# A change to a kernel

A Trainium2 kernel in Tile for eight cores. Each change is traced through the code before it is run; then its result is given, and at the end why.

## The reference

~~~python
import numpy as np
import jax
import jax.numpy as jnp
def _softmax(x, axis=-1):
    return jax.nn.softmax(x, axis=axis)
def _gelu(x):
    return jax.nn.gelu(x, approximate=True)
def _silu(x):
    return jax.nn.silu(x)
def _sigmoid(x):
    return jax.nn.sigmoid(x)
def _layernorm(x, axis=-1, eps=1e-5):
    m = jnp.mean(x, axis=axis, keepdims=True)
    v = jnp.var(x, axis=axis, keepdims=True)
    return (x - m) / jnp.sqrt(v + eps)
def _scatter_add(tgt, idx, src, axis=0):
    return tgt.at[idx].add(src)
def _segment_sum(src, seg, n):
    return jax.ops.segment_sum(src, seg, n)
kernel_name = 'mk_adj_preln_d1_adj_128_a03a24'
def setup_float32(seed: int = 0):
    np.random.seed(seed)
    _w = jnp.asarray
    def _rec_inputs():
        import jax
        import jax.numpy as jnp
        _gk = jax.random.key(0)
        x = -0.000929 + 1 * jax.random.normal(jax.random.fold_in(_gk, 1), (8192, 128), jnp.float32)
        _a = jax.random.bernoulli(jax.random.fold_in(_gk, 2), 0.000976562, (8192, 8192))
        _a = jnp.logical_or(_a, jnp.eye(8192, dtype=bool))
        _af = _a.astype(jnp.float32)
        _af = _af * jax.random.uniform(jax.random.fold_in(_gk, 3), (8192, 8192), jnp.float32, 0.05, 1e+09)
        adj = _af
        return x, adj
    x, adj = _rec_inputs()
    def _L0_gnn_setup():
        import jax, jax.numpy as jnp
        import numpy as np
        N, F_IN, F_OUT, H = (8192, 128, 128, 4)
        NEG = -1000000000.0
        key = jax.random.key(0)
        k1, k2, k3, k4, k5 = jax.random.split(key, 5)
        x = jax.random.normal(k1, (N, F_IN), dtype=jnp.float32)
        edge = jax.random.uniform(k2, (N, N)) < 0.05
        mask = jnp.where(edge, 0.0, NEG).astype(jnp.float32)
        def xavier(k, shape, fan_in, fan_out):
            lim = float(np.sqrt(6.0 / (fan_in + fan_out)))
            return jax.random.uniform(k, shape, minval=-lim, maxval=lim, dtype=jnp.float32)
        W = xavier(k3, (H, F_IN, F_OUT), F_IN, F_OUT)
        a_src = xavier(k4, (H, F_OUT), F_OUT, 1)
        a_tgt = xavier(k5, (H, F_OUT), F_OUT, 1)
        return {'x': x, 'mask': mask, 'W': W, 'a_src': a_src, 'a_tgt': a_tgt}
    _L0_gnn_all = _L0_gnn_setup()
    _L0_gnn_in = {k: v for k, v in _L0_gnn_all.items() if k in ('W', 'a_src', 'a_tgt', )}
    del _L0_gnn_all
    return {
        "x": x,
        "adj": adj,
        "L0_gnn_W": _L0_gnn_in["W"],
        "L0_gnn_a_src": _L0_gnn_in["a_src"],
        "L0_gnn_a_tgt": _L0_gnn_in["a_tgt"],
    }
def reference_float32(x, adj, L0_gnn_W, L0_gnn_a_src, L0_gnn_a_tgt):
    import jax
    import jax.numpy as jnp
    def _L0_gnn_ref(x, mask, W, a_src, a_tgt):
        import jax, jax.numpy as jnp
        import numpy as np
        N, F_IN, F_OUT, H = (8192, 128, 128, 4)
        NEG = -1000000000.0
        proj = jnp.einsum('nf,hfo->hno', x, W)
        s_src = jnp.einsum('hno,ho->hn', proj, a_src)
        s_tgt = jnp.einsum('hno,ho->hn', proj, a_tgt)
        scores = jax.nn.leaky_relu(s_src[:, :, None] + s_tgt[:, None, :], negative_slope=0.2)
        attn = jax.nn.softmax(mask[None, :, :] + scores, axis=1)
        vals = jnp.einsum('hij,hjo->hio', attn, proj)
        vals = vals + x[None, :, :]
        vals = jax.nn.elu(vals)
        return vals.mean(axis=0)
    h = jnp.maximum(_layernorm(x, axis=-1), 0.0)
    x = x + _L0_gnn_ref(h, adj, L0_gnn_W, L0_gnn_a_src, L0_gnn_a_tgt)
    return x
_drawn_inputs = setup_float32
def setup_float32(seed=0):
    import zlib
    import numpy as np
    out = dict(_drawn_inputs(seed))
    spreads = {}
    factors = {}
    for name, (base, spread) in spreads.items():
        noise = np.random.default_rng([zlib.crc32(name.encode()), seed]).standard_normal(out[name].shape)
        drawn = base * np.exp(spread * noise) if base else spread * noise
        out[name] = jnp.asarray(drawn.astype(out[name].dtype))
    for name, factor in factors.items():
        out[name] = (out[name] * factor).astype(out[name].dtype)
    return out
def setup_inputs():
    return {k: jnp.asarray(v).astype(jnp.bfloat16) for k, v in setup_float32(0).items()}
def reference(**inputs):
    out = reference_float32(**{k: v.astype(jnp.float32) for k, v in inputs.items()})
    return jax.tree.map(lambda v: v.astype(jnp.bfloat16), out)
~~~

## The kernel

This version passes the check below.

~~~python
from contextlib import ExitStack
from concourse import mybir, masks
import concourse.bass as bass
from concourse.kernels.custom_comms.mesh import tile_mesh_allgather_device
dt = mybir.dt
AF = mybir.ActivationFunctionType
ALU = mybir.AluOpType
AX = mybir.AxisListType
GROUPS = [list(range(8))]
NC = 8
RT = 8
H = 4
BW = 112
SW = 64
def input_shard_spec():
    rows = ("core_a", "core_b", "hbm")
    return {"x": (rows, None), "adj": (rows, None)}
SIZES = ((8,) * 8, (16,) * 4, (16,) * 4, (16, 16, 16, 8, 4, 4))
SEND = 3
RECV = 8
NMAX = 16
BIG = 6.0e4
KINDS = ("PQVQPQVQVQPQVQQV", "VPVVVQVPVVVVVPVV")
def kind(h, j):
    return KINDS[min(h, 1)][j % 16]
def kernel(tc, ins, outs):
    nc = tc.nc
    f32, bf, f16 = dt.float32, dt.bfloat16, dt.float16
    x, adj = ins["x"], ins["adj"]
    Wd, asd, atd = ins["L0_gnn_W"], ins["L0_gnn_a_src"], ins["L0_gnn_a_tgt"]
    out = outs[0]
    with (
        tc.sbuf_pool(name="const", bufs=1) as cp,
        tc.sbuf_pool(name="work", bufs=2) as wp,
        tc.psum_pool(name="xps", bufs=3) as xp,
        tc.psum_pool(name="accps", bufs=1) as accp,
        ExitStack() as stack,
    ):
        prostack = ExitStack()
        pr = prostack.enter_context(tc.sbuf_pool(name="pro", bufs=1))
        xj = pr.tile([128, RT, 128], bf, name="xj")
        xo = cp.tile([128, RT, 128], bf, name="xo")
        wsb = cp.tile([128, H, 128], bf, name="wsb")
        abc = pr.tile([128, 2 * H, 128], bf, name="abc")
        nc.sync.dma_start(out=xj[:], in_=x[:, :].rearrange("(b p) f -> p b f", p=128))
        nc.scalar.dma_start(out=wsb[:], in_=Wd[:, :, :].rearrange("h f o -> f h o"))
        nc.scalar.dma_start(out=abc[:, 0:H, :], in_=asd[:, :].unsqueeze(0).to_broadcast([128, H, 128]))
        nc.scalar.dma_start(out=abc[:, H:2 * H, :], in_=atd[:, :].unsqueeze(0).to_broadcast([128, H, 128]))
        nc.sync.dma_start(out=xo[:], in_=x[:, :].rearrange("(p b) f -> p b f", p=128))
        adjt = [cp.tile([128, 10, 1024], bf, name=f"adj{k}") for k in range(2)]
        def load_adj(g):
            t = adjt[g % 2]
            c = g % NC
            cols = slice(c * 1024, c * 1024 + 1024)
            for hf in range(2):
                r0 = hf * 512
                nc.sync.dma_start(
                    out=t[0:BW, hf * 5:hf * 5 + 4, :],
                    in_=adj[r0:r0 + 448, cols].rearrange("(b p) j -> p b j", p=BW),
                )
                nc.sync.dma_start(out=t[0:SW, hf * 5 + 4, :], in_=adj[r0 + 448:r0 + 512, cols])
            return t
        idf = pr.tile([128, 128], f32, name="idf")
        idb = cp.tile([128, 128], bf, name="idb")
        idh = cp.tile([128, 128], f16, name="idh")
        ones = pr.tile([128, 128], f32, name="ones")
        masks.make_identity(nc, idf[:])
        nc.vector.tensor_copy(out=idb[:], in_=idf[:])
        nc.vector.tensor_copy(out=idh[:], in_=idf[:])
        nc.vector.memset(ones[:], 1.0)
        onesb = pr.tile([1, 1024], bf, name="onesb")
        nc.vector.memset(onesb[:], 1.0)
        for k in range(2):
            nc.scalar.dma_start(out=adjt[k][BW:BW + 1, :, :], in_=onesb[:].unsqueeze(1).to_broadcast([1, 10, 1024]))
            for q in (4, 9):
                nc.scalar.dma_start(out=adjt[k][SW:SW + 1, q, :], in_=onesb[:])
        aug = cp.tile([128, H, 2, 512], bf, name="aug")
        nc.gpsimd.memset(aug[:], 0.0)
        nc.gpsimd.tensor_copy(
            out=aug[0:BW, :, :, 0:448].rearrange("p h s (b k) -> p (h s) b k", b=4),
            in_=idb[0:BW, 0:BW].unsqueeze(1).unsqueeze(1).to_broadcast([BW, 2 * H, 4, BW]),
        )
        nc.gpsimd.tensor_copy(
            out=aug[0:SW, :, :, 448:512].rearrange("p h s k -> p (h s) k"),
            in_=idb[0:SW, 0:SW].unsqueeze(1).to_broadcast([SW, 2 * H, SW]),
        )
        hpay = cp.tile([128, 1024], bf, name="hpay")
        stpay = cp.tile([128, 64], f32, name="stpay")
        pay0 = hpay[:]
        bst = pr.tile([128, RT, 6], f32, name="bst")
        mv = pr.tile([128, RT, 2], f32, name="mv")
        rstd = pr.tile([128, RT], f32, name="rstd")
        hn = pr.tile([128, RT, 128], bf, name="hn")
        for b in range(RT):
            nc.vector.bn_stats(out=bst[:, b, :], in_=xj[:, b, :])
        for b in range(RT):
            nc.vector.bn_aggr(out=mv[:, b, :], in_=bst[:, b, :])
        nc.vector.tensor_scalar(out=rstd[:], in0=mv[:, :, 1], scalar1=1e-5, scalar2=None, op0=ALU.add)
        nc.scalar.activation(rstd[:], rstd[:], AF.Sqrt)
        nc.vector.reciprocal(out=rstd[:], in_=rstd[:])
        warm = pr.tile([128, 1], f32, name="warm")
        nc.scalar.activation(warm[:], rstd[:, 0:1], AF.Exp, scale=0.0)
        for b in range(RT):
            nc.vector.tensor_scalar(out=hn[:, b, :], in0=xj[:, b, :], scalar1=mv[:, b, 0:1], scalar2=rstd[:, b:b + 1], op0=ALU.subtract, op1=ALU.mult)
        nc.vector.tensor_scalar(out=pay0, in0=hn[:].rearrange("p b f -> p (b f)"), scalar1=0.0, scalar2=None, op0=ALU.max)
        prod = pr.tile([128, H, 128], f32, name="prod")
        wst = pr.tile([128, 2 * H], f32, name="wst")
        wstb = pr.tile([128, 2 * H], bf, name="wstb")
        for k in range(2):
            nc.vector.tensor_tensor(out=prod[:], in0=wsb[:], in1=abc[:, k * H:(k + 1) * H, :], op=ALU.mult)
            nc.vector.tensor_reduce(out=wst[:, k * H:(k + 1) * H], in_=prod[:], op=ALU.add, axis=AX.X)
        nc.vector.tensor_copy(out=wstb[:], in_=wst[:])
        wrep = cp.tile([128, H, 128], bf, name="wrep")
        nc.vector.tensor_copy(out=wrep[:], in_=wst[:, 0:H].unsqueeze(2).to_broadcast([128, H, 128]))
        hT = cp.tile([128, 1024], bf, name="hT")
        hTp = xp.tile([128, 1024], bf, name="X")
        for b in range(RT):
            nc.tensor.transpose(hTp[:, b * 128:b * 128 + 128], pay0[:, b * 128:b * 128 + 128], idb[:])
        nc.vector.tensor_copy(out=hT[:], in_=hTp[:])
        stp = xp.tile([128, RT, 2 * H], f32, name="X")
        for b in range(RT):
            nc.tensor.matmul(stp[:, b, :], hT[:, b * 128:b * 128 + 128], wstb[:], start=(b == 0), stop=True, skip_group_check=True)
        nc.vector.tensor_copy(out=stpay[:], in_=stp[:].rearrange("p b k -> p (b k)"))
        all0 = cp.tile([128, NC, 1024], bf, name="all0")
        allst = cp.tile([128, NC, 64], f32, name="allst")
        tile_mesh_allgather_device(tc, allst[:], stpay[:], "R p f -> S p R f", replica_groups=GROUPS, stream="st")
        tile_mesh_allgather_device(tc, all0[:], hpay[:], "R p f -> S p R f", replica_groups=GROUPS, stream="h")
        s08 = {}
        smx = cp.tile([128, H], f32, name="smx")
        def score_row(h):
            sp = xp.tile([128, 1024], f32, name="X")
            for hf in range(2):
                nc.tensor.matmul(sp[:, hf * 512:hf * 512 + 512], wrep[:, h, :], hT[:, hf * 512:hf * 512 + 512])
            s08[h] = wp.tile([128, 1024], f16, name="s08")
            srow = wp.tile([1, 2, 512], bf, name="srow")
            nc.scalar.activation(srow[0:1, :, :].rearrange("p s k -> p (s k)"), sp[0:1, :], AF.Copy, scale=0.2)
            nc.vector.tensor_reduce(out=smx[:, h:h + 1], in_=sp[:], op=ALU.max, axis=AX.X)
            nc.vector.tensor_scalar(out=s08[h][:], in0=sp[:], scalar1=0.8, scalar2=BIG, op0=ALU.mult, op1=ALU.min)
            nc.sync.dma_start(out=aug[BW:BW + 1, h, :, 0:448], in_=srow[:, :, 0:448])
            nc.sync.dma_start(out=aug[SW:SW + 1, h, :, 448:512], in_=srow[:, :, 448:512])
        score_row(0)
        NJ = NC * RT
        nthr = cp.tile([128, H, NJ], f32, name="nthr")
        base = cp.tile([128, H, NJ], f32, name="base")
        def thresholds(c0, c1, h):
            n = (c1 - c0) * RT
            js = slice(c0 * RT, c1 * RT)
            tcol = allst[:, c0:c1, :].rearrange("p r (b k) -> p r b k", k=2 * H)[:, :, :, H + h]
            zt = wp.tile([128, NC, RT], f32, name="zt", bufs=1)
            z = zt[:, c0:c1, :]
            nv = nthr[:, h, js].rearrange("p (r b) -> p r b", b=RT)
            bv = base[:, h, js].rearrange("p (r b) -> p r b", b=RT)
            nc.vector.tensor_scalar(out=nv, in0=tcol, scalar1=-0.8, scalar2=BIG, op0=ALU.mult, op1=ALU.min)
            nc.vector.tensor_scalar(out=nv, in0=nv, scalar1=-BIG, scalar2=None, op0=ALU.max)
            nc.vector.tensor_scalar(out=z, in0=tcol, scalar1=smx[:, h:h + 1], scalar2=None, op0=ALU.add)
            nc.vector.scalar_tensor_tensor(out=z, in0=z, scalar=0.2, in1=z, op0=ALU.mult, op1=ALU.max)
            nc.vector.tensor_tensor(out=bv, in0=tcol, in1=z, op=ALU.subtract)
        thresholds(0, 1, 0)
        prostack.close()
        wtp = stack.enter_context(tc.sbuf_pool(name="wts", bufs=29, reuse_waits="tile"))
        amax = cp.tile([128, NJ], f32, name="amax")
        racc = cp.tile([128, 1024], f32, name="racc")
        def col_max(g, t):
            c = g % NC
            t1 = wp.tile([128, 4, 1024], bf, name="t1", bufs=1)
            def fold(o, i0, i1):
                return lambda: nc.vector.tensor_tensor(out=o, in0=i0, in1=i1, op=ALU.max)
            yield fold(t1[0:BW, 0:2, :], t[0:BW, 0:2, :], t[0:BW, 2:4, :])
            yield fold(t1[0:BW, 2:4, :], t[0:BW, 5:7, :], t[0:BW, 7:9, :])
            yield fold(t1[0:BW, 0:2, :], t1[0:BW, 0:2, :], t1[0:BW, 2:4, :])
            yield fold(t1[0:BW, 0, :], t1[0:BW, 0, :], t1[0:BW, 1, :])
            yield fold(t1[0:SW, 0, :], t1[0:SW, 0, :], t[0:SW, 4, :])
            yield fold(t1[0:SW, 0, :], t1[0:SW, 0, :], t[0:SW, 9, :])
            tp = []
            def flip():
                tp.append(xp.tile([128, RT, BW], bf, name="X"))
                for b in range(RT):
                    nc.tensor.transpose(tp[0][:, b, :], t1[0:BW, 0, b * 128:b * 128 + 128], idb[0:BW, 0:BW])
            yield flip
            js = slice(c * RT, c * RT + RT)
            yield lambda: nc.vector.tensor_reduce(out=amax[:, js], in_=tp[0][:], op=ALU.max, axis=AX.X)
        def open_group(h, j0, n):
            js = slice(j0, j0 + n)
            bias = wp.tile([128, NMAX], f32, name="bias", bufs=4)
            pay = wp.tile([128, 2, n], f32, name="pay", bufs=4)
            nc.vector.tensor_tensor(out=bias[:, 0:n], in0=base[:, h, js], in1=amax[:, js], op=ALU.subtract)
            nc.vector.tensor_tensor(out=pay[:, 0, :], in0=amax[:, js], in1=base[:, h, js], op=ALU.subtract)
            return bias, pay
        def tile_y(h, j):
            y = wp.tile([128, 1024], f16, name="y", bufs=6)
            eng = nc.vector if kind(h, j) == "Q" else nc.gpsimd
            eng.tensor_scalar(out=y[:], in0=s08[h][:], scalar1=nthr[:, h, j:j + 1], scalar2=None, op0=ALU.max)
            return y
        def fill(h, j, t, y):
            jt = j % RT
            X = xp.tile([128, 1024], f32, name="X")
            if y is not None:
                for hf in range(2):
                    nc.tensor.matmul(X[:, hf * 512:hf * 512 + 512], idh[:], y[:, hf * 512:hf * 512 + 512], start=True, stop=True, skip_group_check=True)
            for hf in range(2):
                for b in range(5):
                    k, n = (BW + 1, BW) if b < 4 else (SW + 1, SW)
                    o = hf * 512 + b * BW
                    nc.tensor.matmul(
                        X[:, o:o + n], t[0:k, hf * 5 + b, jt * 128:jt * 128 + 128], aug[0:k, h, hf, b * BW:b * BW + n],
                        start=(y is None and b == 0), stop=True, skip_group_check=True,
                    )
            return X
        def weigh(h, j, X, y, bias, pay, q):
            kd = kind(h, j)
            w = wtp.tile([128, 1024], bf, name="w")
            src = X
            if kd == "V":
                src = wp.tile([128, 1024], f32, name="xv", bufs=3)
                nc.vector.scalar_tensor_tensor(out=src[:], in0=s08[h][:], scalar=nthr[:, h, j:j + 1], in1=X[:], op0=ALU.max, op1=ALU.add)
            nc.scalar.activation(w[:], src[:], AF.Exp, bias=bias[:, q:q + 1], accum_out=pay[:, 1, q:q + 1])
            return w
        def send(n, pay):
            ev = wp.tile([128, NC, 2, n], f32, name="ev", bufs=4)
            tile_mesh_allgather_device(
                tc, ev[:].rearrange("p r k q -> p r (k q)"), pay[:].rearrange("p k a -> p (k a)"),
                "R p f -> S p R f", replica_groups=GROUPS, stream="l",
            )
            return ev
        def receive(n, pay, ev):
            mx = wp.tile([128, NMAX], f32, name="mx")
            d = wp.tile([128, NC + 1, NMAX], f32, name="d")
            el = wp.tile([128, NC, NMAX], f32, name="el")
            lg = wp.tile([128, NMAX], f32, name="lg")
            cc = wp.tile([128, NMAX], f32, name="cc", bufs=4)
            nc.vector.tensor_reduce(out=mx[:, 0:n], in_=ev[:, :, 0, :].rearrange("p r q -> p q r"), op=ALU.max, axis=AX.X)
            nc.vector.tensor_tensor(out=d[:, 0:NC, 0:n], in0=ev[:, :, 0, :], in1=mx[:, 0:n].unsqueeze(1).to_broadcast([128, NC, n]), op=ALU.subtract)
            nc.vector.tensor_tensor(out=d[:, NC, 0:n], in0=pay[:, 0, :], in1=mx[:, 0:n], op=ALU.subtract)
            nc.scalar.activation(d[:, :, 0:n], d[:, :, 0:n], AF.Exp)
            def rest():
                nc.vector.tensor_tensor(out=el[:, :, 0:n], in0=d[:, 0:NC, 0:n], in1=ev[:, :, 1, :], op=ALU.mult)
                nc.vector.tensor_reduce(out=lg[:, 0:n], in_=el[:, :, 0:n].rearrange("p r q -> p q r"), op=ALU.add, axis=AX.X)
                nc.vector.reciprocal(out=lg[:, 0:n], in_=lg[:, 0:n])
                nc.vector.tensor_tensor(out=cc[:, 0:n], in0=lg[:, 0:n], in1=d[:, NC, 0:n], op=ALU.mult)
            return cc, rest
        def scale(eng, j, cc, q):
            c, jt = divmod(j, RT)
            hc = wp.tile([128, 128], bf, name="hc", bufs=8)
            eng.tensor_scalar(
                out=hc[:], in0=all0[:, c, jt * 128:jt * 128 + 128],
                scalar1=cc[:, q:q + 1], scalar2=1.0, op0=ALU.mult, op1=ALU.mult,
            )
            return hc
        acc = {}
        def main(h, j, hcq, w):
            if h not in acc:
                acc[h] = accp.tile([128, 1024], f32, name="acc")
            for hf in range(2):
                nc.tensor.matmul(
                    acc[h][:, hf * 512:hf * 512 + 512], hcq[:], w[:, hf * 512:hf * 512 + 512],
                    start=(j == 0), stop=(j == NJ - 1),
                )
        def finish(h):
            z = wp.tile([128, 1024], bf, name="z", bufs=1)
            nc.vector.tensor_copy(out=z[:], in_=acc[h][:])
            v = xp.tile([128, RT, 128], f32, name="X")
            for b in range(RT):
                zb = z[:].rearrange("f (p b) -> f b p", b=RT)
                hb = hT[:].rearrange("f (p b) -> f b p", b=RT)
                nc.tensor.matmul(v[:, b, :], zb[:, b, :], wsb[:, h, :], start=(b % 4 == 0), stop=True, skip_group_check=True)
                nc.tensor.matmul(v[:, b, :], hb[:, b, :], idb[:], start=False, stop=True, skip_group_check=True)
            vf = v[:].rearrange("p b o -> p (b o)")
            mn = wp.tile([128, 1024], f32, name="mn", bufs=1)
            nc.vector.tensor_scalar(out=mn[:], in0=vf, scalar1=0.0, scalar2=None, op0=ALU.min)
            nc.scalar.activation(mn[:], mn[:], AF.Exp)
            if h == 0:
                nc.vector.scalar_tensor_tensor(out=racc[:], in0=vf, scalar=0.0, in1=mn[:], op0=ALU.max, op1=ALU.add)
            else:
                nc.vector.scalar_tensor_tensor(out=mn[:], in0=vf, scalar=0.0, in1=mn[:], op0=ALU.max, op1=ALU.add)
                nc.vector.tensor_tensor(out=racc[:], in0=racc[:], in1=mn[:], op=ALU.add)
        groups = []
        for h in range(H):
            j0 = 0
            for n in SIZES[h]:
                groups.append((h, j0, n))
                j0 += n
        order = [(h, j) for h in range(H) for j in range(NJ)]
        at = {0: load_adj(0), 1: load_adj(1)}
        for op in col_max(0, at[0]):
            op()
        thresholds(1, NC, 0)
        ys = {}
        def want_y(k):
            if k < len(order) and kind(*order[k]) != "V":
                ys[k] = tile_y(*order[k])
        gof, first = {}, {}
        for gi, (h, j0, n) in enumerate(groups):
            first[len(gof)] = gi
            for q in range(n):
                gof[len(gof)] = (gi, q)
        events = {}
        def when(k, f):
            events.setdefault(k, []).append(f)
        opened, todo, bg = {}, [], []
        K = len(order)
        def end_group(gi, k):
            h, j0, n = groups[gi]
            bias, pay, ws = opened[gi]
            got = {}
            def do_send():
                got["ev"] = send(n, pay)
            def do_receive():
                got["cc"], got["rest"] = receive(n, pay, got["ev"])
            def do_rest():
                got["rest"]()
                todo.extend((h, j0 + i, got["cc"], i, ws[i]) for i in range(n))
            last = gi == len(groups) - 1
            when(k + (0 if last else SEND), do_send)
            when(k + RECV, do_receive)
            when(k + RECV + 2, do_rest)
        def drain(n, eng):
            for _ in range(min(n, len(todo))):
                h, j, cc, q, w = todo.pop(0)
                main(h, j, scale(eng, j, cc, q), w)
                if j == NJ - 1:
                    if h < H - 1:
                        finish(h)
        with tc.manual_schedule(engines={mybir.EngineType.PE, mybir.EngineType.DVE, mybir.EngineType.Activation}):
            for k in range(5):
                want_y(k)
            for k, (h, j) in enumerate(order):
                gi, q = gof[k]
                g = h * NC + j // RT
                if k in first:
                    _, j0, n = groups[first[k]]
                    opened[gi] = open_group(h, j0, n) + ([],)
                bias, pay, ws = opened[gi]
                if h == 0 and j % RT == 3 and g + 1 < NC:
                    bg += list(col_max(g + 1, at[g + 1]))
                if h + 1 < H and j == 40:
                    bg.append(lambda h=h: score_row(h + 1))
                    bg.append(lambda h=h: thresholds(0, NC, h + 1))
                want_y(k + 5)
                for _ in range(2):
                    if bg:
                        bg.pop(0)()
                y = ys.pop(k, None)
                X = fill(h, j, at[g], y if kind(h, j) != "V" else None)
                ws.append(weigh(h, j, X, y, bias, pay, q))
                if q == groups[gi][2] - 1:
                    end_group(gi, k)
                if j % RT == RT - 1 and g + 2 < H * NC:
                    at[g + 2] = load_adj(g + 2)
                for f in events.pop(k, []):
                    f()
                drain(1 if len(todo) <= 17 else 2, nc.gpsimd)
            for kk in sorted(events):
                for f in events[kk]:
                    f()
            drain(len(todo), nc.vector)
            finish(H - 1)
        stack.close()
        fp = stack.enter_context(tc.sbuf_pool(name="finp", bufs=1, reuse_waits="tile"))
        res = cp.tile([128, 1024], bf, name="res")
        nc.vector.tensor_scalar(out=racc[:], in0=racc[:], scalar1=0.25, scalar2=-1.0, op0=ALU.mult, op1=ALU.add)
        nc.vector.tensor_tensor(out=res[:], in0=racc[:], in1=xo[:].rearrange("p b f -> p (b f)"), op=ALU.add)
        fin = fp.tile([128, NC, 1024], bf, name="fin")
        tile_mesh_allgather_device(tc, fin[:], res[:], "R p f -> S p R f", replica_groups=GROUPS)
        nc.sync.dma_start(out=out[:, :].rearrange("(r p b) f -> p r (b f)", r=NC, p=128), in_=fin[:])
~~~

## The check

Each version is built for the chip and then run in the instruction-level simulator with its race detector on. The run must end, and the outputs must be finite and agree with the reference within bounds. A version can fail by a data race, a semaphore race, a deadlock, NaN or inf, wrong values, a read of memory that it has not written, or a refusal by the build. The simulator fills memory that was never written with NaN and refuses most reads of bytes that still belong to an earlier tile. Tile gives a tile its slot at its first write; tiles of one tag take their slots in the order in which the code first writes them, while other ready work may be reordered; a deadlock over slots is found when the kernel is built.

## Change 1, to the kernel above

~~~diff
--- before.py
+++ after.py
@@ -20,7 +20,7 @@
 RECV = 8
 NMAX = 16
 BIG = 6.0e4
-KINDS = ("PQVQPQVQVQPQVQQV", "VPVVVQVPVVVVVPVV")
+KINDS = ("PQVQVQVPVQVQVPVQ", "VVPVVVVPVVVVPVVV")
 def kind(h, j):
     return KINDS[min(h, 1)][j % 16]
 def kernel(tc, ins, outs):
@@ -70,10 +70,12 @@
         nc.vector.memset(ones[:], 1.0)
         onesb = pr.tile([1, 1024], bf, name="onesb")
         nc.vector.memset(onesb[:], 1.0)
+        warm = pr.tile([1, 1], f32, name="warm")
+        nc.scalar.activation(warm[:], ones[0:1, 0:1], AF.Exp)
         for k in range(2):
-            nc.scalar.dma_start(out=adjt[k][BW:BW + 1, :, :], in_=onesb[:].unsqueeze(1).to_broadcast([1, 10, 1024]))
+            nc.sync.dma_start(out=adjt[k][BW:BW + 1, :, :], in_=onesb[:].unsqueeze(1).to_broadcast([1, 10, 1024]))
             for q in (4, 9):
-                nc.scalar.dma_start(out=adjt[k][SW:SW + 1, q, :], in_=onesb[:])
+                nc.sync.dma_start(out=adjt[k][SW:SW + 1, q, :], in_=onesb[:])
         aug = cp.tile([128, H, 2, 512], bf, name="aug")
         nc.gpsimd.memset(aug[:], 0.0)
         nc.gpsimd.tensor_copy(
@@ -95,11 +97,10 @@
             nc.vector.bn_stats(out=bst[:, b, :], in_=xj[:, b, :])
         for b in range(RT):
             nc.vector.bn_aggr(out=mv[:, b, :], in_=bst[:, b, :])
+        half = pr.tile([128, RT], f32, name="half")
+        nc.gpsimd.memset(half[:], -0.5)
         nc.vector.tensor_scalar(out=rstd[:], in0=mv[:, :, 1], scalar1=1e-5, scalar2=None, op0=ALU.add)
-        nc.scalar.activation(rstd[:], rstd[:], AF.Sqrt)
-        nc.vector.reciprocal(out=rstd[:], in_=rstd[:])
-        warm = pr.tile([128, 1], f32, name="warm")
-        nc.scalar.activation(warm[:], rstd[:, 0:1], AF.Exp, scale=0.0)
+        nc.gpsimd.tensor_tensor(out=rstd[:], in0=rstd[:], in1=half[:], op=ALU.pow)
         for b in range(RT):
             nc.vector.tensor_scalar(out=hn[:, b, :], in0=xj[:, b, :], scalar1=mv[:, b, 0:1], scalar2=rstd[:, b:b + 1], op0=ALU.subtract, op1=ALU.mult)
         nc.vector.tensor_scalar(out=pay0, in0=hn[:].rearrange("p b f -> p (b f)"), scalar1=0.0, scalar2=None, op0=ALU.max)
@@ -126,7 +127,6 @@
         tile_mesh_allgather_device(tc, allst[:], stpay[:], "R p f -> S p R f", replica_groups=GROUPS, stream="st")
         tile_mesh_allgather_device(tc, all0[:], hpay[:], "R p f -> S p R f", replica_groups=GROUPS, stream="h")
         s08 = {}
-        smx = cp.tile([128, H], f32, name="smx")
         def score_row(h):
             sp = xp.tile([128, 1024], f32, name="X")
             for hf in range(2):
@@ -134,7 +134,6 @@
             s08[h] = wp.tile([128, 1024], f16, name="s08")
             srow = wp.tile([1, 2, 512], bf, name="srow")
             nc.scalar.activation(srow[0:1, :, :].rearrange("p s k -> p (s k)"), sp[0:1, :], AF.Copy, scale=0.2)
-            nc.vector.tensor_reduce(out=smx[:, h:h + 1], in_=sp[:], op=ALU.max, axis=AX.X)
             nc.vector.tensor_scalar(out=s08[h][:], in0=sp[:], scalar1=0.8, scalar2=BIG, op0=ALU.mult, op1=ALU.min)
             nc.sync.dma_start(out=aug[BW:BW + 1, h, :, 0:448], in_=srow[:, :, 0:448])
             nc.sync.dma_start(out=aug[SW:SW + 1, h, :, 448:512], in_=srow[:, :, 448:512])
@@ -142,6 +141,10 @@
         NJ = NC * RT
         nthr = cp.tile([128, H, NJ], f32, name="nthr")
         base = cp.tile([128, H, NJ], f32, name="base")
+        smx = cp.tile([128, H], f32, name="smx")
+        nc.vector.tensor_reduce(
+            out=smx[:], in_=allst[:].rearrange("p r (b k) -> p k (r b)", k=2 * H)[:, 0:H, :], op=ALU.max, axis=AX.X,
+        )
         def thresholds(c0, c1, h):
             n = (c1 - c0) * RT
             js = slice(c0 * RT, c1 * RT)
@@ -157,7 +160,7 @@
             nc.vector.tensor_tensor(out=bv, in0=tcol, in1=z, op=ALU.subtract)
         thresholds(0, 1, 0)
         prostack.close()
-        wtp = stack.enter_context(tc.sbuf_pool(name="wts", bufs=29, reuse_waits="tile"))
+        wtp = stack.enter_context(tc.sbuf_pool(name="wts", bufs=28, reuse_waits="tile"))
         amax = cp.tile([128, NJ], f32, name="amax")
         racc = cp.tile([128, 1024], f32, name="racc")
         def col_max(g, t):
@@ -223,20 +226,15 @@
             )
             return ev
         def receive(n, pay, ev):
-            mx = wp.tile([128, NMAX], f32, name="mx")
-            d = wp.tile([128, NC + 1, NMAX], f32, name="d")
-            el = wp.tile([128, NC, NMAX], f32, name="el")
+            d = wp.tile([128, NC, NMAX], f32, name="d")
             lg = wp.tile([128, NMAX], f32, name="lg")
             cc = wp.tile([128, NMAX], f32, name="cc", bufs=4)
-            nc.vector.tensor_reduce(out=mx[:, 0:n], in_=ev[:, :, 0, :].rearrange("p r q -> p q r"), op=ALU.max, axis=AX.X)
-            nc.vector.tensor_tensor(out=d[:, 0:NC, 0:n], in0=ev[:, :, 0, :], in1=mx[:, 0:n].unsqueeze(1).to_broadcast([128, NC, n]), op=ALU.subtract)
-            nc.vector.tensor_tensor(out=d[:, NC, 0:n], in0=pay[:, 0, :], in1=mx[:, 0:n], op=ALU.subtract)
+            nc.vector.tensor_tensor(out=d[:, :, 0:n], in0=ev[:, :, 0, :], in1=pay[:, 0, :].unsqueeze(1).to_broadcast([128, NC, n]), op=ALU.subtract)
             nc.scalar.activation(d[:, :, 0:n], d[:, :, 0:n], AF.Exp)
             def rest():
-                nc.vector.tensor_tensor(out=el[:, :, 0:n], in0=d[:, 0:NC, 0:n], in1=ev[:, :, 1, :], op=ALU.mult)
-                nc.vector.tensor_reduce(out=lg[:, 0:n], in_=el[:, :, 0:n].rearrange("p r q -> p q r"), op=ALU.add, axis=AX.X)
-                nc.vector.reciprocal(out=lg[:, 0:n], in_=lg[:, 0:n])
-                nc.vector.tensor_tensor(out=cc[:, 0:n], in0=lg[:, 0:n], in1=d[:, NC, 0:n], op=ALU.mult)
+                nc.vector.scalar_tensor_tensor(out=d[:, :, 0:n], in0=d[:, :, 0:n], scalar=1e30, in1=ev[:, :, 1, :], op0=ALU.min, op1=ALU.mult)
+                nc.vector.tensor_reduce(out=lg[:, 0:n], in_=d[:, :, 0:n].rearrange("p r q -> p q r"), op=ALU.add, axis=AX.X)
+                nc.vector.reciprocal(out=cc[:, 0:n], in_=lg[:, 0:n])
             return cc, rest
         def scale(eng, j, cc, q):
             c, jt = divmod(j, RT)
@@ -257,22 +255,27 @@
                 )
         def finish(h):
             z = wp.tile([128, 1024], bf, name="z", bufs=1)
-            nc.vector.tensor_copy(out=z[:], in_=acc[h][:])
-            v = xp.tile([128, RT, 128], f32, name="X")
-            for b in range(RT):
-                zb = z[:].rearrange("f (p b) -> f b p", b=RT)
-                hb = hT[:].rearrange("f (p b) -> f b p", b=RT)
-                nc.tensor.matmul(v[:, b, :], zb[:, b, :], wsb[:, h, :], start=(b % 4 == 0), stop=True, skip_group_check=True)
-                nc.tensor.matmul(v[:, b, :], hb[:, b, :], idb[:], start=False, stop=True, skip_group_check=True)
-            vf = v[:].rearrange("p b o -> p (b o)")
-            mn = wp.tile([128, 1024], f32, name="mn", bufs=1)
-            nc.vector.tensor_scalar(out=mn[:], in0=vf, scalar1=0.0, scalar2=None, op0=ALU.min)
-            nc.scalar.activation(mn[:], mn[:], AF.Exp)
+            e = wp.tile([128, 1024], f32, name="e", bufs=1)
+            rv = wp.tile([128, 1024], f32, name="rv", bufs=1)
+            yield lambda: nc.vector.tensor_copy(out=z[:], in_=acc[h][:])
+            def project():
+                v = xp.tile([128, RT, 128], f32, name="X")
+                for b in range(RT):
+                    zb = z[:].rearrange("f (p b) -> f b p", b=RT)
+                    hb = hT[:].rearrange("f (p b) -> f b p", b=RT)
+                    nc.tensor.matmul(v[:, b, :], zb[:, b, :], wsb[:, h, :], start=(b % 4 == 0), stop=True, skip_group_check=True)
+                    nc.tensor.matmul(v[:, b, :], hb[:, b, :], idb[:], start=False, stop=True, skip_group_check=True)
+                vf = v[:].rearrange("p b o -> p (b o)")
+                nc.scalar.activation(e[:], vf, AF.Exp)
+                nc.vector.tensor_scalar(out=rv[:], in0=vf, scalar1=0.0, scalar2=None, op0=ALU.max)
+            yield project
             if h == 0:
-                nc.vector.scalar_tensor_tensor(out=racc[:], in0=vf, scalar=0.0, in1=mn[:], op0=ALU.max, op1=ALU.add)
+                yield lambda: nc.vector.scalar_tensor_tensor(out=racc[:], in0=e[:], scalar=1.0, in1=rv[:], op0=ALU.min, op1=ALU.add)
             else:
-                nc.vector.scalar_tensor_tensor(out=mn[:], in0=vf, scalar=0.0, in1=mn[:], op0=ALU.max, op1=ALU.add)
-                nc.vector.tensor_tensor(out=racc[:], in0=racc[:], in1=mn[:], op=ALU.add)
+                def add():
+                    nc.vector.scalar_tensor_tensor(out=rv[:], in0=e[:], scalar=1.0, in1=rv[:], op0=ALU.min, op1=ALU.add)
+                    (nc.gpsimd if h < H - 1 else nc.vector).tensor_tensor(out=racc[:], in0=racc[:], in1=rv[:], op=ALU.add)
+                yield add
         groups = []
         for h in range(H):
             j0 = 0
@@ -312,14 +315,13 @@
             last = gi == len(groups) - 1
             when(k + (0 if last else SEND), do_send)
             when(k + RECV, do_receive)
-            when(k + RECV + 2, do_rest)
+            when(k + RECV + 1, do_rest)
         def drain(n, eng):
             for _ in range(min(n, len(todo))):
                 h, j, cc, q, w = todo.pop(0)
                 main(h, j, scale(eng, j, cc, q), w)
-                if j == NJ - 1:
-                    if h < H - 1:
-                        finish(h)
+                if j == NJ - 1 and h < H - 1:
+                    bg[0:0] = list(finish(h))
         with tc.manual_schedule(engines={mybir.EngineType.PE, mybir.EngineType.DVE, mybir.EngineType.Activation}):
             for k in range(5):
                 want_y(k)
@@ -336,7 +338,7 @@
                     bg.append(lambda h=h: score_row(h + 1))
                     bg.append(lambda h=h: thresholds(0, NC, h + 1))
                 want_y(k + 5)
-                for _ in range(2):
+                for _ in range(2 if h == 0 and j < 56 else 1):
                     if bg:
                         bg.pop(0)()
                 y = ys.pop(k, None)
@@ -348,12 +350,13 @@
                     at[g + 2] = load_adj(g + 2)
                 for f in events.pop(k, []):
                     f()
-                drain(1 if len(todo) <= 17 else 2, nc.gpsimd)
+                drain(1 if len(todo) <= 17 and K - k > 24 else 2, nc.gpsimd)
             for kk in sorted(events):
                 for f in events[kk]:
                     f()
-            drain(len(todo), nc.vector)
-            finish(H - 1)
+                drain(len(todo), nc.vector)
+            for op in finish(H - 1):
+                op()
         stack.close()
         fp = stack.enter_context(tc.sbuf_pool(name="finp", bufs=1, reuse_waits="tile"))
         res = cp.tile([128, 1024], bf, name="res")
~~~

### Trace

1. The diff, in order.
   - KINDS: two new 16-letter strings.
   - `warm` becomes [1,1] and is moved; the `onesb` DMAs go from scalar to sync.
   - `half` is added. `rstd` is a Pool `pow` instead of Sqrt plus reciprocal.
   - `smx` moves from a max over `sp` to a max over `allst`.
   - `wts` goes from 29 to 28 slots.
   - `receive` loses `mx`, `el` and the last row of `d`, and gains `min 1e30`.
   - `finish` becomes a generator with tags `z`, `e` and `rv`, queued in `bg`.
   - `do_rest` moves from k+10 to k+9. The rate of `bg`, the drain rule and the tail loop change.

2. KINDS. Counting gives 16 letters in each string, so `j % 16` stays in range. The second string has no Q, so DVE makes no `y` after head 0. `want_y` and the `fill` call after the pop of `ys` both test the same `kind`. At most tiles k to k+5 hold a `y`, which is 6 slots.

3. Prologue. `ones` is memset before `warm` reads `ones[0:1, 0:1]`. The sync DMAs write rows 112 and 64 of `adjt`, while `load_adj` writes rows 0..111 and, for q 4 and 9, rows 0..63, so the bytes are disjoint. `half` is fully written before `pow`. DVE writes `rstd` as variance + 1e-5, which is positive, and Pool raises it to -0.5. All operands are SBUF fp32, so the PSUM bar on GpSimd does not apply. The Trainium skill does not say whether Pool has `pow`; a small doubt stays with the build.

4. `smx`. Is the wrong quantity maximised? `allst` is [128, 8, 64], split into r=8, b=8, k=8. The strides of r and b are 64 and 8, so `(r b)` merges into 64 entries. Columns 0..3 are source scores, because `wst[:, 0:H]` comes from `asd`. The result is a maximum per partition over 64 nodes, no longer over all nodes and no longer the same on each partition. It feeds only `base = tcol - z`, an exponent offset. `bias = base - amax` and `pay[:, 0] = amax - base` carry the same offset with opposite sign, so it cancels in the normalisation. With scores of spread near 1, the shortfall is a few units, so exp grows by a modest factor in fp32. The gather writes all of `allst` before the reduce, and Tile orders that read.

5. `receive`. Now `d = off_r - off_own` and `cc = 1 / sum(exp(d) * sum_r)`. The old form multiplied by `exp(off_own - mx)` and divided by `sum(exp(off_r - mx) * sum_r)`, which is the same ratio. When another core holds an edge near 1e9 and this one has none, d is near 1e9 and exp gives inf. Does inf spread? The next instruction on `d` is `scalar=1e30, ... op0=ALU.min, op1=ALU.mult`: the minimum comes first, giving 1e30, times a finite sum of at most some thousands. Eight terms stay near 1e34, below fp32's limit, and the reciprocal is a normal number. The true weight there is zero, so the tiny one is harmless. A d near -1e9 gives 0 times a finite sum. The core's own term is exp(0)=1 times its positive sum, so lg is not zero. The inf exists only inside `d`; the printed check asks for finite outputs.

6. `w` slots. Can weigh(k) want a slot whose main matmul is issued later? Head 0: group 0..7 has rest at 7+9=16, so tile i has its main at i+16. Head 1: group 64..79 has rest at 88, `todo` is 16, one drain per trip, so main(i) comes at i+24. weigh(k) needs main(k-28), issued at k-4, three trips earlier. Group 80..95 rests at 104, just after tile 79 went at 103. Head 3: group 208..223 rests at 232, where `K - k` is 24, so two per trip finish it by 239. Group 224..239 rests at 248; by weigh(252), tiles through 231 are consumed and only 224 is needed. The 28 slots suffice.

7. Tail. Group 240..247 rests at 256, 248..251 receives at 259 and rests at 260, 252..255 sends at 255 and rests at 264. The loop drains after each event, and `finish(3)` follows main of j=63. `ev` holds at most three live tiles here and `pay` no more than four. `d` has two slots, each held from k+8 to k+9.

8. `finish`. `list(finish(h))` runs the generator through, so `z`, `e`, `rv` are named at once but take slots at their first writes, in the queued operations. `v` is local to `project`. Does the next head's accumulator block on a copy not yet issued? Main (0,63) is issued at k=79 and the copy at k=80, while main (1,0) comes at 88. Main (1,63) comes at 151; the copy is popped in trip 152 before that trip's drain issues main (2,0). PE therefore waits only on an earlier DVE instruction.

9. PSUM. `X` uses 3 times 2 banks and `acc` 2, all eight. `v` takes an X slot before that trip's fill; its readers, the Exp and the max, are issued in the same `project`, so the slot frees. They read the same banks on two engines, which collide on silicon by the Trainium skill's PSUM page; Tile's bank tracking orders them.

10. Values of `finish`. min(exp v,1) + max(v,0) - 1 is elu; the -1 is applied once after the 0.25. v is a few units, so exp does not overflow. For heads 1 and 2, Pool adds `rv` into `racc`, all SBUF; head 2's add is ordered before head 3's DVE add by the tracked `racc` access. Reuse of `rv` waits on Pool's read.

11. `bg`. The eight column-max steps queued at j=51 pop two per trip and end at 54, before the group at 56 reads `amax`. `score_row` and `thresholds`, queued at j=40, are done long before the next head's first `want_y` at j=59.

12. Space. Growth is `e` and `rv` 8192 against `mn` 4096, less 2048 for `w`, 1024 for `el`, 256 for `mx` and `d`: about 768 bytes. The visible pools sum near 202,100 bytes against about 212,992, so about 10 KiB is left.

13. Weighing. No ordering or slot fault was met. The riskiest new access is the inf written by Exp into `d`; `op0=ALU.min` with 1e30 closes it before any product. Next are the unlisted Pool `pow` and the 28 slots, which the counts close. A pass is forecast.

Verdict before the run: it passes the check (chance of passing: 77 in 100).

### Result

The version produced NaN or inf.

~~~text
concourse.bass_interp.WorkerFailure: Worker process crashed during simulation: 1 (exit code 1), 2 (exit code 1), 3 (exit code 1), 4 (exit code 1)
Worker 1 raised bass_rust.NonfiniteError: dt.float32@d_607_set:[[128, 128], [16, 8], [1, 8]]_acted has 1998 nonfinite elements, 24.3896484375%
(The other workers' errors are in this exception's `raised`, and on stderr.)
~~~

## Trying a fix

Step 5 already found the inf: Exp on `d` where `ev[:, :, 0, :]` exceeds `pay[:, 0, :]` by nearly 1e9. Worker 1 reports it in `d_607_set`, 1998 of 128*8*8 elements. The later `min` by 1e30 cannot help, because the write itself is refused. The exponent needs the bound.

~~~diff
--- before.py
+++ after.py
@@ -231,4 +231,5 @@
             cc = wp.tile([128, NMAX], f32, name="cc", bufs=4)
             nc.vector.tensor_tensor(out=d[:, :, 0:n], in0=ev[:, :, 0, :], in1=pay[:, 0, :].unsqueeze(1).to_broadcast([128, NC, n]), op=ALU.subtract)
+            nc.vector.tensor_scalar(out=d[:, :, 0:n], in0=d[:, :, 0:n], scalar1=60.0, scalar2=None, op0=ALU.min)
             nc.scalar.activation(d[:, :, 0:n], d[:, :, 0:n], AF.Exp)
             def rest():
~~~

The bound of 60 keeps Exp near 1e26, so every element of `d` is finite. Eight products with sums of some thousands stay far below fp32's limit, and `cc` stays normal. A core whose exponent is cut keeps a weight near 1e-26 of its own, where the true weight is smaller still. No tile or slot is added. The remaining risk is a fault in `finish` or the tail, which the early stop would have hidden. Chance of passing: 85 in 100.

The patched version passed the check.

The run confirms that a bound of 60 before Exp ends the error, and that `finish`, the 28 slots and the tail pass this check; the patched version was not run on a chip. This cures the fault at the price of one more DVE instruction per group. The "nearly 1e9" named before the run is too narrow: an excess above about 88.7 suffices. The `min` by 1e30 is now idle. Exp of `vf` in `project` is unbounded too, and rests on step 10's few units.

## Why change 1 failed

The deciding rule comes from the message: the simulator rejects nonfinite output of an `activation` when it is written, whatever a later instruction makes of it.

Before the change, `mx`, the maximum over all cores, protected these lines: no exponent of either subtraction exceeded 0. Since `base` is the same on every core, the new difference is one of two `amax` values, and fp32 exp overflows above about 88.7.

On a chip the inf would be cut to 1e30 before the product and leave finite, negligible weights, so only the checker objects.

The trace in hindsight. Step 5 did the right arithmetic and then closed wrongly: "The inf exists only inside `d`; the printed check asks for finite outputs." It took "outputs" to mean only the kernel's final tensor, while the list of failures under the check says "NaN or inf" without limiting it to the result. Step 13 repeated the error by letting `op0=ALU.min` close the risk one instruction late.

Step 4 says the old `smx` ran over all nodes. It reduced `sp`, which is built from this core's `hT`, so it covered only the core's own 1024 nodes. The conclusion that the offset cancels still stands. In step 6, a main issued at k-4 is four trips before weigh(k), not three; 28 slots still suffice, and the patched version was built and ran with them.

To carry over. When a softmax merge stops subtracting the maximum over all cores, and the exponent can then pass about 88.7 in fp32, bound it before Exp. A clamp on Exp's result comes after the nonfinite value that the simulator already rejects.
